# Alternate PSUM banks for the Q transposes in the attention loop, with the waits that guard both banks

A Trainium2 kernel in raw Bass, reviewed for correctness before it was run.

## The reference

~~~python
import numpy as np
import jax
import jax.numpy as jnp
def _softmax(x, axis=-1):
    return jax.nn.softmax(x, axis=axis)
def _gelu(x):
    return jax.nn.gelu(x, approximate=True)
def _silu(x):
    return jax.nn.silu(x)
def _sigmoid(x):
    return jax.nn.sigmoid(x)
def _layernorm(x, axis=-1, eps=1e-05):
    m = jnp.mean(x, axis=axis, keepdims=True)
    v = jnp.var(x, axis=axis, keepdims=True)
    return (x - m) / jnp.sqrt(v + eps)
def _scatter_add(tgt, idx, src, axis=0):
    return tgt.at[idx].add(src)
def _segment_sum(src, seg, n):
    return jax.ops.segment_sum(src, seg, n)
kernel_name = 'mk_prb_d1_jaxref_r8_b76f73'
def setup_inputs(seed: int=0):
    np.random.seed(seed)
    _w = jnp.asarray
    def _L0_attn_setup():
        import jax, jax.numpy as jnp
        import numpy as np
        D_MODEL = 128
        D_STATE = 128
        EXPAND = 2
        HEADDIM = 64
        NGROUPS = 1
        D_INNER = EXPAND * D_MODEL
        NHEADS = D_INNER // HEADDIM
        N_ANGLES = D_STATE // 2 // 2
        CHUNK = 64
        DT_MIN, DT_MAX, DT_FLOOR, A_FLOOR = (0.001, 0.1, 0.0001, 0.0001)
        EPS = 1e-05
        BATCH, SEQLEN = (2, 256)
        def _rope(t, theta):
            na = theta.shape[-1]
            x1, x2, rest = (t[..., :na], t[..., na:2 * na], t[..., 2 * na:])
            c, s = (jnp.cos(theta), jnp.sin(theta))
            return jnp.concatenate([x1 * c - x2 * s, x1 * s + x2 * c, rest], axis=-1)
        def _rmsnorm(t, w):
            var = jnp.mean(t * t, axis=-1, keepdims=True)
            return t * jax.lax.rsqrt(var + EPS) * w
        def _forward(u, W_in, W_out, dt_bias, B_bias, C_bias, B_norm_w, C_norm_w, D):
            b, L, _ = u.shape
            proj = u @ W_in
            sizes = [D_INNER, D_INNER, D_STATE * NGROUPS, D_STATE * NGROUPS, NHEADS, NHEADS, NHEADS, N_ANGLES]
            z, x, Bg, Cg, dd_dt, dd_A, trap, angles = jnp.split(proj, np.cumsum(sizes)[:-1], axis=-1)
            z = z.reshape(b, L, NHEADS, HEADDIM)
            x = x.reshape(b, L, NHEADS, HEADDIM)
            a = jnp.minimum(-jax.nn.softplus(dd_A), -A_FLOOR)
            dt = jax.nn.softplus(dd_dt + dt_bias)
            adt = a * dt
            theta = jnp.cumsum(angles[:, :, None, :] * dt[..., None], axis=1)
            Bn = _rmsnorm(Bg, B_norm_w)
            Cn = _rmsnorm(Cg, C_norm_w)
            K = _rope(Bn[:, :, None, :] + B_bias, theta)
            Q = _rope(Cn[:, :, None, :] + C_bias, theta)
            beta = jax.nn.sigmoid(trap)
            g1 = beta * dt
            dt_prev = jnp.pad(dt[:, :-1], ((0, 0), (1, 0), (0, 0)))
            g2 = (1.0 - beta) * jnp.exp(adt) * dt_prev
            Kp = jnp.pad(K[:, :-1], ((0, 0), (1, 0), (0, 0), (0, 0)))
            xp = jnp.pad(x[:, :-1], ((0, 0), (1, 0), (0, 0), (0, 0)))
            nc = L // CHUNK
            ch = lambda t: t.reshape(b, nc, CHUNK, *t.shape[2:])
            Qc, Kc, Kpc, xc, xpc = (ch(Q), ch(K), ch(Kp), ch(x), ch(xp))
            g1c, g2c, adtc = (ch(g1), ch(g2), ch(adt))
            ell = jnp.cumsum(adtc, axis=2)
            decay = jnp.exp(ell[:, :, :, None, :] - ell[:, :, None, :, :])
            mask = jnp.tril(jnp.ones((CHUNK, CHUNK), bool))
            decay = jnp.where(mask[None, None, :, :, None], decay, 0.0)
            S1 = jnp.einsum('bcihn,bcjhn->bcijh', Qc, Kc) * g1c[:, :, None, :, :] * decay
            S2 = jnp.einsum('bcihn,bcjhn->bcijh', Qc, Kpc) * g2c[:, :, None, :, :] * decay
            y_intra = jnp.einsum('bcijh,bcjhp->bcihp', S1, xc) + jnp.einsum('bcijh,bcjhp->bcihp', S2, xpc)
            dec_end = jnp.exp(ell[:, :, -1:, :] - ell)
            Wsum = jnp.einsum('bcjh,bcjhp,bcjhn->bchpn', g1c * dec_end, xc, Kc) + jnp.einsum('bcjh,bcjhp,bcjhn->bchpn', g2c * dec_end, xpc, Kpc)
            chunk_decay = jnp.exp(ell[:, :, -1, :])
            def step(Hprev, inp):
                wc, cd = inp
                return (cd[:, :, None, None] * Hprev + wc, Hprev)
            H0 = jnp.zeros((b, NHEADS, HEADDIM, D_STATE), u.dtype)
            _, Hprevs = jax.lax.scan(step, H0, (jnp.moveaxis(Wsum, 1, 0), jnp.moveaxis(chunk_decay, 1, 0)))
            Hprevs = jnp.moveaxis(Hprevs, 0, 1)
            y_inter = jnp.einsum('bcihn,bcih,bchpn->bcihp', Qc, jnp.exp(ell), Hprevs)
            y = (y_intra + y_inter).reshape(b, L, NHEADS, HEADDIM)
            y = y + D[None, None, :, None] * x
            y = y * jax.nn.silu(z)
            return y.reshape(b, L, D_INNER) @ W_out
        key = jax.random.key(seed)
        ks = jax.random.split(key, 4)
        d_in_proj = 2 * D_INNER + 2 * D_STATE * NGROUPS + 3 * NHEADS + N_ANGLES
        u = jax.random.normal(ks[0], (BATCH, SEQLEN, D_MODEL), jnp.float32)
        W_in = jax.random.normal(ks[1], (D_MODEL, d_in_proj), jnp.float32) * 0.02
        W_out = jax.random.normal(ks[2], (D_INNER, D_MODEL), jnp.float32) * 0.02
        _dt = jnp.exp(jax.random.uniform(ks[3], (NHEADS,), jnp.float32) * (np.log(DT_MAX) - np.log(DT_MIN)) + np.log(DT_MIN))
        _dt = jnp.maximum(_dt, DT_FLOOR)
        dt_bias = _dt + jnp.log(-jnp.expm1(-_dt))
        return dict(u=u, W_in=W_in, W_out=W_out, dt_bias=dt_bias, B_bias=jnp.ones((NHEADS, D_STATE), jnp.float32), C_bias=jnp.ones((NHEADS, D_STATE), jnp.float32), B_norm_w=jnp.ones((D_STATE,), jnp.float32), C_norm_w=jnp.ones((D_STATE,), jnp.float32), D=jnp.ones((NHEADS,), jnp.float32))
    _L0_attn_in = _L0_attn_setup()
    def _L0_ffn_setup():
        import jax, jax.numpy as jnp
        import numpy as np
        B, N, D, F, E, K = (4, 256, 128, 512, 16, 2)
        EPS = 1e-05
        key = jax.random.key(seed)
        ks = jax.random.split(key, 6)
        scaled = lambda k, shape, fan: jax.random.normal(k, shape, jnp.float32) / np.float32(np.sqrt(fan))
        return {'x': jax.random.normal(ks[0], (B, N, D), jnp.float32), 'Wr': scaled(ks[1], (D, E), D), 'br': jnp.zeros((E,), jnp.float32), 'W1': scaled(ks[2], (E, D, F), D), 'W3': scaled(ks[3], (E, D, F), D), 'W2': scaled(ks[4], (E, F, D), F), 'gamma': jnp.ones((E, D), jnp.float32), 'beta': jnp.zeros((E, D), jnp.float32)}
    _L0_ffn_in = _L0_ffn_setup()
    _d = {'L0_attn_u': _L0_attn_in['u'], 'L0_attn_W_in': _L0_attn_in['W_in'], 'L0_attn_W_out': _L0_attn_in['W_out'], 'L0_attn_dt_bias': _L0_attn_in['dt_bias'], 'L0_attn_B_bias': _L0_attn_in['B_bias'], 'L0_attn_C_bias': _L0_attn_in['C_bias'], 'L0_attn_B_norm_w': _L0_attn_in['B_norm_w'], 'L0_attn_C_norm_w': _L0_attn_in['C_norm_w'], 'L0_attn_D': _L0_attn_in['D'], 'L0_ffn_Wr': _L0_ffn_in['Wr'], 'L0_ffn_br': _L0_ffn_in['br'], 'L0_ffn_W1': _L0_ffn_in['W1'], 'L0_ffn_W3': _L0_ffn_in['W3'], 'L0_ffn_W2': _L0_ffn_in['W2'], 'L0_ffn_gamma': _L0_ffn_in['gamma'], 'L0_ffn_beta': _L0_ffn_in['beta']}
    _x0 = _d['L0_attn_u']
    _d['L0_attn_u'] = jax.random.normal(jax.random.fold_in(jax.random.key(seed), 1), (4, 512, 128), dtype=_x0.dtype)
    del _x0
    return _d
def reference(L0_attn_u, L0_attn_W_in, L0_attn_W_out, L0_attn_dt_bias, L0_attn_B_bias, L0_attn_C_bias, L0_attn_B_norm_w, L0_attn_C_norm_w, L0_attn_D, L0_ffn_Wr, L0_ffn_br, L0_ffn_W1, L0_ffn_W3, L0_ffn_W2, L0_ffn_gamma, L0_ffn_beta):
    def _L0_attn_ref(u, W_in, W_out, dt_bias, B_bias, C_bias, B_norm_w, C_norm_w, D):
        import jax, jax.numpy as jnp
        import numpy as np
        D_MODEL = 128
        D_STATE = 128
        EXPAND = 2
        HEADDIM = 64
        NGROUPS = 1
        D_INNER = EXPAND * D_MODEL
        NHEADS = D_INNER // HEADDIM
        N_ANGLES = D_STATE // 2 // 2
        CHUNK = 64
        DT_MIN, DT_MAX, DT_FLOOR, A_FLOOR = (0.001, 0.1, 0.0001, 0.0001)
        EPS = 1e-05
        BATCH, SEQLEN = (2, 256)
        def _rope(t, theta):
            na = theta.shape[-1]
            x1, x2, rest = (t[..., :na], t[..., na:2 * na], t[..., 2 * na:])
            c, s = (jnp.cos(theta), jnp.sin(theta))
            return jnp.concatenate([x1 * c - x2 * s, x1 * s + x2 * c, rest], axis=-1)
        def _rmsnorm(t, w):
            var = jnp.mean(t * t, axis=-1, keepdims=True)
            return t * jax.lax.rsqrt(var + EPS) * w
        def _forward(u, W_in, W_out, dt_bias, B_bias, C_bias, B_norm_w, C_norm_w, D):
            b, L, _ = u.shape
            proj = u @ W_in
            sizes = [D_INNER, D_INNER, D_STATE * NGROUPS, D_STATE * NGROUPS, NHEADS, NHEADS, NHEADS, N_ANGLES]
            z, x, Bg, Cg, dd_dt, dd_A, trap, angles = jnp.split(proj, np.cumsum(sizes)[:-1], axis=-1)
            z = z.reshape(b, L, NHEADS, HEADDIM)
            x = x.reshape(b, L, NHEADS, HEADDIM)
            a = jnp.minimum(-jax.nn.softplus(dd_A), -A_FLOOR)
            dt = jax.nn.softplus(dd_dt + dt_bias)
            adt = a * dt
            theta = jnp.cumsum(angles[:, :, None, :] * dt[..., None], axis=1)
            Bn = _rmsnorm(Bg, B_norm_w)
            Cn = _rmsnorm(Cg, C_norm_w)
            K = _rope(Bn[:, :, None, :] + B_bias, theta)
            Q = _rope(Cn[:, :, None, :] + C_bias, theta)
            beta = jax.nn.sigmoid(trap)
            g1 = beta * dt
            dt_prev = jnp.pad(dt[:, :-1], ((0, 0), (1, 0), (0, 0)))
            g2 = (1.0 - beta) * jnp.exp(adt) * dt_prev
            Kp = jnp.pad(K[:, :-1], ((0, 0), (1, 0), (0, 0), (0, 0)))
            xp = jnp.pad(x[:, :-1], ((0, 0), (1, 0), (0, 0), (0, 0)))
            nc = L // CHUNK
            ch = lambda t: t.reshape(b, nc, CHUNK, *t.shape[2:])
            Qc, Kc, Kpc, xc, xpc = (ch(Q), ch(K), ch(Kp), ch(x), ch(xp))
            g1c, g2c, adtc = (ch(g1), ch(g2), ch(adt))
            ell = jnp.cumsum(adtc, axis=2)
            decay = jnp.exp(ell[:, :, :, None, :] - ell[:, :, None, :, :])
            mask = jnp.tril(jnp.ones((CHUNK, CHUNK), bool))
            decay = jnp.where(mask[None, None, :, :, None], decay, 0.0)
            S1 = jnp.einsum('bcihn,bcjhn->bcijh', Qc, Kc) * g1c[:, :, None, :, :] * decay
            S2 = jnp.einsum('bcihn,bcjhn->bcijh', Qc, Kpc) * g2c[:, :, None, :, :] * decay
            y_intra = jnp.einsum('bcijh,bcjhp->bcihp', S1, xc) + jnp.einsum('bcijh,bcjhp->bcihp', S2, xpc)
            dec_end = jnp.exp(ell[:, :, -1:, :] - ell)
            Wsum = jnp.einsum('bcjh,bcjhp,bcjhn->bchpn', g1c * dec_end, xc, Kc) + jnp.einsum('bcjh,bcjhp,bcjhn->bchpn', g2c * dec_end, xpc, Kpc)
            chunk_decay = jnp.exp(ell[:, :, -1, :])
            def step(Hprev, inp):
                wc, cd = inp
                return (cd[:, :, None, None] * Hprev + wc, Hprev)
            H0 = jnp.zeros((b, NHEADS, HEADDIM, D_STATE), u.dtype)
            _, Hprevs = jax.lax.scan(step, H0, (jnp.moveaxis(Wsum, 1, 0), jnp.moveaxis(chunk_decay, 1, 0)))
            Hprevs = jnp.moveaxis(Hprevs, 0, 1)
            y_inter = jnp.einsum('bcihn,bcih,bchpn->bcihp', Qc, jnp.exp(ell), Hprevs)
            y = (y_intra + y_inter).reshape(b, L, NHEADS, HEADDIM)
            y = y + D[None, None, :, None] * x
            y = y * jax.nn.silu(z)
            return y.reshape(b, L, D_INNER) @ W_out
        return _forward(u, W_in, W_out, dt_bias, B_bias, C_bias, B_norm_w, C_norm_w, D)
    def _L0_ffn_ref(x, Wr, br, W1, W3, W2, gamma, beta):
        import jax, jax.numpy as jnp
        import numpy as np
        B, N, D, F, E, K = (4, 256, 128, 512, 16, 2)
        EPS = 1e-05
        b, n, d = x.shape
        e = Wr.shape[1]
        xf = x.reshape(-1, d)
        logits = xf @ Wr + br
        probs = jax.nn.softmax(logits, axis=-1)
        vals, idx = jax.lax.top_k(probs, K)
        w = vals / vals.sum(axis=-1, keepdims=True)
        combine = jnp.zeros((xf.shape[0], e), x.dtype)
        for k in range(K):
            combine = combine + w[:, k:k + 1] * jax.nn.one_hot(idx[:, k], e, dtype=x.dtype)
        out = jnp.zeros_like(xf)
        for ei in range(e):
            h = jax.nn.silu(xf @ W1[ei]) * (xf @ W3[ei])
            y = h @ W2[ei]
            mu = y.mean(axis=-1, keepdims=True)
            var = ((y - mu) ** 2).mean(axis=-1, keepdims=True)
            y = (y - mu) * jax.lax.rsqrt(var + EPS) * gamma[ei] + beta[ei]
            out = out + combine[:, ei:ei + 1] * y
        return out.reshape(b, n, d)
    x = L0_attn_u
    xn = _layernorm(x, axis=-1)
    x = x + _L0_attn_ref(xn, L0_attn_W_in, L0_attn_W_out, L0_attn_dt_bias, L0_attn_B_bias, L0_attn_C_bias, L0_attn_B_norm_w, L0_attn_C_norm_w, L0_attn_D) + _L0_ffn_ref(xn, L0_ffn_Wr, L0_ffn_br, L0_ffn_W1, L0_ffn_W3, L0_ffn_W2, L0_ffn_gamma, L0_ffn_beta)
    return x
_drawn_inputs = setup_inputs
def setup_inputs(seed=0):
    import zlib
    import numpy as np
    out = dict(_drawn_inputs(seed))
    spreads = {'L0_attn_B_bias': (1.0, 0.6),
     'L0_attn_C_bias': (1.0, 0.6),
     'L0_attn_B_norm_w': (1.0, 0.6),
     'L0_attn_C_norm_w': (1.0, 0.6),
     'L0_attn_D': (1.0, 0.6),
     'L0_ffn_br': (0.0, 0.1),
     'L0_ffn_gamma': (1.0, 0.2),
     'L0_ffn_beta': (0.0, 0.1)}
    factors = {}
    for name, (base, spread) in spreads.items():
        noise = np.random.default_rng([zlib.crc32(name.encode()), seed]).standard_normal(out[name].shape)
        drawn = base * np.exp(spread * noise) if base else spread * noise
        out[name] = jnp.asarray(drawn.astype(out[name].dtype))
    for name, factor in factors.items():
        out[name] = (out[name] * factor).astype(out[name].dtype)
    return out
~~~

## The kernel before

This version passed the check below.

Parts that the change does not touch are left out, as marked.

~~~python
import concourse.bass as bass
from concourse import mybir
from contextlib import ExitStack
def build(nc, A_u, A_Win, A_Wout, A_dtb, A_Bb, A_Cb, A_Bw, A_Cw, A_D, A_Wr, A_br, A_W1, A_W3, A_W2,
          A_gamma, A_beta, A_out):
    fp32, bf16, fp16, i32 = mybir.dt.float32, mybir.dt.bfloat16, mybir.dt.float16, mybir.dt.int32
    ALU = mybir.AluOpType
    ACT = mybir.ActivationFunctionType
    X = mybir.AxisListType.X
    P = 128
    NBATCH, SEQ, DM = A_u.shape
    NT = NBATCH * SEQ // P
    TB = SEQ // P
    T = NT * P
    NH, DS = A_Bb.shape
    DI = A_Wout.shape[0]
    HD = DI // NH
    NA = (A_Win.shape[1] - 2 * DI - 2 * DS - 3 * NH)
    NE, _, F = A_W1.shape
    FC = F // P
    TOPK = 2
    NQ = TOPK * NT
    ZX, BC = 2 * DI, 2 * DS
    NARROW = 3 * NH + NA + NE
    WIDE = ZX + BC
    H = P // 2
    HALVES = (TOPK * T - NE) // H + NE
    NFULL = TOPK * T // P
    NMIX = NE // 2
    assert HALVES - 2 * NFULL <= 2 * NMIX
    NB = NFULL + NMIX
    NU = NFULL + 2 * NMIX
    DUMP = 1 + TOPK * T
    NRES = DUMP + NB * P
    SETS = 4
    HALF = 3
    SLOTS = 2 * HALF
    FIVE, MIXED = 5, 2
    assert T <= 2048 and NA == 32
    assert NB == FIVE * NMIX and 2 * NB == FIVE * NT
    PRE = 8480
    RESTS = 7
    WARM = 6
    WARM_ROUTING = 3
    ARMS = (4, 5, 7)
    THETA = (4, 5, 7, 3)
    ARMS_READ = (7, 8, 6, 0)
    CUT = (0, 1, 3, 2)
    Z_BANKS = (6, 7, 2, 3, 4, 5, 6, 7)
    EPS = 1e-5
    A_FLOOR = 1e-4
    SUMMED = 8
    ROWS = ((8, 10), (10, 12), (12, 14), (14, 16))
    MAGIC = 1.5 * 2.0 ** 23
    INV_2PI = 0.15915494309189535
    TWO_PI = 6.2831845
    HALF_PI = 1.5707963267948966
    TINY = 1e-37
    NEG = -1e30
    xn_dram = nc.dram_tensor("xn_dram", [T, DM], fp32, kind="Internal").ap()
    l_dram = nc.dram_tensor("l_dram", [NT, NH * P], fp32, kind="Internal").ap()
    e_dram = nc.dram_tensor("e_dram", [NT, NH * P], fp32, kind="Internal").ap()
    res_dram = nc.dram_tensor("res_dram", [NRES, DM], fp32, kind="Internal").ap()
    ctx = ExitStack()
    with ctx:
        def sb(name, shape, dt=fp32):
            return ctx.enter_context(nc.sbuf_tensor(name, shape, dt))
        def sem(name):
            return ctx.enter_context(nc.semaphore(name))
        def sems(name, n):
            return [sem(f"{name}{j}") for j in range(n)]
        bank = [ctx.enter_context(nc.psum_tensor(f"bank{i}", [P, 512], fp32)) for i in range(8)]
        w_up = sb("w_up", [P, SETS, 2, F])
# ... lines 74 to 82 left out
        dskip = sb("dskip", [P, NH])
        ident = sb("ident", [P, P])
        iota_e = sb("iota_e", [P, NE])
        mhalf = sb("mhalf", [P, NT])
# ... lines 87 to 101 left out
        rms = sb("rms", [P, 2])
        kq = sb("kq", [P, 2, NH, DS])
        ang = sb("ang", [P, NH * NA])
        trig = sb("trig", [P, 2, NH, NA])
        rot = sb("rot", [P, 4, 2, NH, NA])
        flat_rot = rot[:, :, :, :, :].rearrange("p r q h n -> p (r q h n)")
        kqT = sb("kqT", [P, 2, NH * P])
        sd = sb("sd", [P, NH, P])
        bn_kq = sd[:, 0:2, :]
# ... lines 111 to 138 left out
        def scratch(shape, dt=fp32):
# ... lines 140 to 142 left out
            flat = pre[:, :]
            words = n if dt not in (bf16, fp16) else (n + 1) // 2
            v = flat[:, used[0]:used[0] + words]
            used[0] += words
# ... lines 147 to 150 left out
            if len(shape) == 4:
                v = v.rearrange("p (a b c) -> p a b c", b=shape[2], c=shape[3])
            return v
        low = scratch([P, P])
        ones = scratch([P, P])
# ... lines 156 to 218 left out
        both_h = scratch([P, NT, NE], bf16)
        lane_h = (kqT[:, :, :].rearrange("p q c -> p (q c)").bitcast(fp16).rearrange("p (t l) -> p t l", l=P),
                  flat_rot.bitcast(fp16).rearrange("p (t l) -> p t l", l=P))
        row_h = blk[:, :, :].rearrange("p s d -> p (s d)")[:, 0:NQ * NB // 2].bitcast(fp16)\
            .rearrange("p (q b) -> p q b", b=NB)
        cut_ = [kq[:, q, :, :].rearrange("p h n -> p (h n)") for q in range(2)]
        assert used[0] <= PRE, used[0]
        x_in = sems("x_in", NBATCH)
# ... lines 227 to 229 left out
        l_in, e_in = sems("l_in", len(ROWS)), sems("e_in", 2)
        consts_set, later_set, pool_step, dve_step, act_step = (sem(n) for n in (
            "consts_set", "later_set", "pool_step", "dve_step", "act_step"))
        var_ready, rstd_ready, xnA_ready, xnV_ready, xnT_psum, xnT_ready, nar_psum, nar_ready = (sem(n) for n in (
            "var_ready", "rstd_ready", "xnA_ready", "xnV_ready", "xnT_psum", "xnT_ready", "nar_psum", "nar_ready"))
        spt_ready, spe_ready, spu_ready, spl_ready, spr_ready, bete_ready, bet1_ready = (sem(n) for n in (
            "spt_ready", "spe_ready", "spu_ready", "spl_ready", "spr_ready", "bete_ready", "bet1_ready"))
        adt_ready, L_psum, L_exp, L_copied, lrow_ready, erow_ready, bet_ready, betn_psum, omb_ready, turns_ready, theta_psum, theta_ready = (
            sem(n) for n in ("adt_ready", "L_psum", "L_exp", "L_copied", "lrow_ready", "erow_ready", "bet_ready", "betn_psum", "omb_ready",
                             "turns_ready", "theta_psum", "theta_ready"))
        top_in, top_out, both_ready, pos_psum, hot_ready, perm_psum, expert_ready, expert_psum, dtp_ready = (sem(n) for n in (
            "top_in", "top_out", "both_ready", "pos_psum", "hot_ready", "perm_psum", "expert_ready", "expert_psum",
            "dtp_ready"))
        pos_used, gidx_ready, sidx_ready, blk_e_ready = (sem(n) for n in (
            "pos_used", "gidx_ready", "sidx_ready", "blk_e_ready"))
        z_psum, z_ready, turns_cut, lg_read, tot_psum = (sem(n) for n in (
            "z_psum", "z_ready", "turns_cut", "lg_read", "tot_psum"))
        g_ready, lng_ready, wstate_ready, lnw_ready, rows_cut, arm_psum, decay_ready, own_ready, decay_done = (
            sem(n) for n in ("g_ready", "lng_ready", "wstate_ready", "lnw_ready", "rows_cut", "arm_psum", "decay_ready", "own_ready",
                             "decay_done"))
        names = ("x_psum bc_psum sq_done ms_ready rms_ready k0_ready q0_ready ang_ready"
                 " trig_ready xd_ready rot_dve rot_pool k_rot kT_psum qT_psum kT_ready qT_ready"
                 " score_psum sd_ready x_ready xs_ready gate_ready qs_ready inter_psum intra_psum state_psum bcw_ready"
                 " state_dec state_ready y_ready out_psum acc_done")
        s = {n: sem(n) for n in names.split()}
        fnames = ("blkT_psum blkT_ready h1_psum h3_psum gl_ready hm_ready y_psum"
                  " st_ready mv_ready ve_ready rstd_ready yc_ready res_ready turned_psum turned")
        f = {n: sem("f_" + n) for n in fnames.split()}
        blk_in, gam_in, res_out = sems("f_blk_in", SLOTS), sems("f_gam_in", SLOTS), sems("f_res_out", SLOTS)
        up_in, w2_in = sems("f_up_in", SETS), sems("f_w2_in", SETS)
        res_in = sems("res_in", 4)
        second_ready, fin_ready, fin_step, out_done = (sem(n) for n in (
            "second_ready", "fin_ready", "fin_step", "out_done"))
        PARTS = (0, 4, 9, 13, NT)
        BY_ACT = (0, 1)
        block = ctx.enter_context(nc.Block())
        def bc(ap, n, k):
            v = ap.unsqueeze(k + 1)
            shape = list(v.shape)
            shape[k + 1] = n
            return v.to_broadcast(shape)
        def nth(b, of):
            return b // of + 1
        def exists(b):
            return 0 <= b < NB
        def mixed(b):
            return 0 <= b < NB and b % FIVE == MIXED
        def mixes(b):
            return max(0, (b + FIVE - 1 - MIXED) // FIVE)
        def entry(b):
            return NFULL + mixes(b) if mixed(b) else b - mixes(b)
        def sets(b):
            u = b + mixes(b)
            return (u, u + 1) if mixed(b) else (u,)
        def user(u):
            return [b for b in range(NB) if u in sets(b)][0]
        def expert(u):
            b = user(u)
            return NFULL + 2 * mixes(b) + u - sets(b)[0] if mixed(b) else entry(b)
        def gammas(b):
            return sum(64 if mixed(c) else 32 for c in range(b % SLOTS, b + 1, SLOTS))
        def again(eng, sem_, v):
            if v > 0:
                eng.wait_ge(sem_, v)
        def blocks_of(t):
            b0 = FIVE * (t // 2) + 2 * (t % 2)
            return list(range(b0, b0 + 2 + t % 2))
        def weave(iteration):
            for t in range(NT + 1):
                iteration(t, t < NT, t > 0, (blocks_of(t) + [None])[0:3])
        def wait_xn(eng, t):
            b = t // TB
            if b in BY_ACT:
                eng.wait_ge(xnA_ready, BY_ACT.index(b) * TB + t % TB + 1)
            else:
                eng.wait_ge(xnV_ready, (b - len(BY_ACT)) * TB + t % TB + 1)
        @block.sync
        def _(sp_):
# ... lines 308 to 329 left out
            def load(u):
# ... lines 331 to 338 left out
                again(sp_, f["res_ready"], b - SLOTS + 1)
                lo, hi = (part * H, (part + 1) * H) if mixed(b) else (0, P)
                for v, w in ((gam, A_gamma), (shift_y, A_beta)):
                    sp_.dma_start(v[lo:hi, b % SLOTS, :], w[bass.ds(e, 1), :].to_broadcast([hi - lo, DM]))\
# ... lines 343 to 362 left out
            for t in range(NT):
                for b in blocks_of(t):
                    if t >= 2 and b == blocks_of(t)[0]:
                        load_row(t)
                    for u in sets(b):
# ... lines 368 to 386 left out
        def _(pool):
            g = nc.gpsimd
            n = [0]
            def link(ins):
                n[0] += 1
                ins.then_inc(pool_step, 1)
                pool.wait_ge(pool_step, n[0])
            for m, v in ((ident, 0.0), (ones, 1.0), (tri, 1.0), (low, 1.0), (shift, 0.0), (wrap, 0.0),
                         (mhalf, -0.5), (ident_h, 0.0), (ones_h, 1.0), (tri_h, 1.0), (half_pi, HALF_PI)):
                last = g.memset(m[:, :], v)
            g.memset(neg_h[:, :, :], 0.0)
            link(g.iota(iota_e[:, :], [[1, NE]], base=0, channel_multiplier=0, allow_small_or_imprecise_dtypes=True))
            for m, cmp, fill, b0, cm, step in (
                    (ident, ALU.not_equal, 1.0, 0, 1, -1), (ident_h, ALU.not_equal, 1.0, 0, 1, -1),
                    (tri, ALU.is_ge, 0.0, 0, -1, 1), (tri_h, ALU.is_ge, 0.0, 0, -1, 1),
                    (low, ALU.is_gt, 0.0, 0, 1, -1), (shift, ALU.not_equal, 1.0, -1, 1, -1),
# ... lines 403 to 407 left out
            for b in range(NBATCH):
                c = slice(b * TB, (b + 1) * TB)
                pool.wait_ge(var_ready, b + 1)
                if b in BY_ACT:
                    link(g.tensor_tensor(rx[:, c], vx[:, c], mhalf[:, c], ALU.pow))
                    g.tensor_tensor(nmr[:, c], negm[:, c], rx[:, c], ALU.mult).then_inc(rstd_ready, 1)
                else:
                    g.tensor_tensor(rx[:, c], vx[:, c], mhalf[:, c], ALU.pow).then_inc(rstd_ready, 1)
            g.iota(at_full, [[0, 1]], base=0, channel_multiplier=1, allow_small_or_imprecise_dtypes=True)
# ... lines 417 to 478 left out
            def gather(b):
                if not exists(b):
                    return
                again(pool, f["blkT_psum"], b - SLOTS + 1)
                g.indirect_dma_start(out=blk[:, b % SLOTS, :], out_offset=None, in_=xn_dram,
# ... lines 484 to 494 left out
            def rot_sine(t):
# ... lines 496 to 499 left out
                sn = bc(trig[:, 0, :, :], 2, 0)
                x1, x2 = kq[:, :, :, 0:NA], kq[:, :, :, NA:2 * NA]
                g.tensor_tensor(rot[:, 1], x2, sn, ALU.mult).then_inc(s["rot_pool"], 1)
                g.tensor_tensor(rot[:, 3], x1, sn, ALU.mult).then_inc(s["rot_pool"], 1)
# ... lines 504 to 512 left out
            def weigh_q(t):
                pool.wait_ge(s["qT_ready"], t + 1)
                pool.wait_ge(e_in[t % 2], 16 * (t // 2 + 1))
                again(pool, s["inter_psum"], t)
                g.tensor_tensor(qs[:, :], kqT[:, 1, :], e_row[:, t % 2, :], ALU.mult).then_inc(s["qs_ready"], 1)
            def finish(b):
                if not exists(b):
                    return
                pool.wait_ge(f["ve_ready"], b + 1)
                again(pool, f["res_ready"], b)
                g.tensor_tensor(rstd[:, :], mv[:, 1:2], mhalf[:, 0:1], ALU.pow).then_inc(f["rstd_ready"], 1)
            def store(b):
                if not exists(b):
                    return
                pool.wait_ge(f["res_ready"], b + 1)
                g.indirect_dma_start(out=res_dram, in_=res[:, b % HALF, :], in_offset=None,
                                     out_offset=bass.IndirectOffsetOnAxis(ap=sidx[:, entry(b):entry(b) + 1], axis=0))\
                    .then_inc(res_out[b % SLOTS], 16)
            def iteration(t, first, second, blocks):
                b0, b1, b2 = blocks
                if b0 is not None:
                    finish(b0 - 2)
                if first and t > 0:
                    rms_pow(t)
                if b0 is not None:
                    gather(b0 + SLOTS)
                if first and t > 0:
                    rot_sine(t)
                if b0 is not None:
# ... lines 542 to 554 left out
            weave(iteration)
        @block.tensor
        def _(pe):
            m = nc.tensor.matmul
            pe.wait_ge(consts_set, 8)
            for _ in range(WARM):
                m(bank[7][:, :], ones_h[:, :], neg_h[:, :, :].rearrange("p h i -> p (h i)"), start=True, stop=True)
            per = NT // 2
            for b in range(NBATCH + 1):
                if b < NBATCH:
                    for j in range(TB):
                        t = b * TB + j
                        wait_xn(pe, t)
                        nc.tensor.transpose(bank[b][:, j * P:(j + 1) * P], xrow[:, t, :], ident[:, :])\
                            .then_inc(xnT_psum, 1)
                        if b < 2:
# ... lines 571 to 595 left out
            W = NT * NH
# ... lines 597 to 636 left out
                if k == TOPK - 1:
                    last.then_inc(perm_psum, 1)
            def project_x(t):
                again(pe, s["x_ready"], t)
                again(pe, s["xs_ready"], t)
                again(pe, s["xd_ready"], t)
                m(bank[0][:, 0:DI], xnT[:, t * P:(t + 1) * P], w_in[:, DI:2 * DI], start=True, stop=True)\
                    .then_inc(s["x_psum"], 1)
            def project_bc(t):
                again(pe, s["state_ready"], t - 1)
                m(bank[1][:, 0:BC], xnT[:, t * P:(t + 1) * P], w_in[:, ZX:WIDE], start=True, stop=True)\
                    .then_inc(s["bc_psum"], 1)
            for t in range(SUMMED):
                sum_decays(t)
            sum_turns(0)
            pe.wait_ge(pos_used, 1)
            project_x(0)
            project_bc(0)
            invert(0)
            pe.wait_ge(expert_ready, 1)
            pe.wait_ge(omb_ready, 1)
            nc.tensor.transpose(bank[3][0:1, 0:NU], full_n[0:NU], ident[0:NU, 0:NU]).then_inc(expert_psum, 1)
            sum_turns(1)
            sum_turns(2)
            invert(1)
            sum_turns(3)
            def turn_kq(t):
                pe.wait_ge(s["k_rot"], 2 * (t + 1))
                if t == 0:
                    pe.wait_ge(lrow_ready, 1)
                    pe.wait_ge(theta_ready, CUT.index(3) + 1)
                again(pe, s["sd_ready"], t)
                for h in range(NH):
                    last = nc.tensor.transpose(bank[2][:, h * P:(h + 1) * P], kq[:, 0, h, :], ident[:, :])
                last.then_inc(s["kT_psum"], 1)
                again(pe, s["y_ready"], t)
                for h in range(NH):
                    last = nc.tensor.transpose(bank[3][:, h * P:(h + 1) * P], kq[:, 1, h, :], ident[:, :])
                last.then_inc(s["qT_psum"], 1)
            def state_product(t):
                pe.wait_ge(s["xs_ready"], t + 1)
                again(pe, s["state_ready"], t)
                for h in range(NH):
                    last = m(bank[1][:, DI + h * HD:DI + (h + 1) * HD], kq[:, 0, h, :], xs_w[:, h, :],
                             start=True, stop=True)
                last.then_inc(s["state_psum"], 1)
            def scores(u):
                pe.wait_ge(s["kT_ready"], u + 1)
                pe.wait_ge(s["qT_ready"], u + 1)
                for h in range(NH):
                    last = m(bank[2][:, h * P:(h + 1) * P], kqT[:, 0, h * P:(h + 1) * P],
                             kqT[:, 1, h * P:(h + 1) * P], start=True, stop=True)
                last.then_inc(s["score_psum"], 1)
            def inter(u):
                again(pe, s["acc_done"], u)
                pe.wait_ge(s["xd_ready"], u + 1)
                for c in range(2):
                    m(bank[3][:, c * P:(c + 1) * P], x_d[:, u % 2, 2 * c:2 * c + 2, :].rearrange("p h d -> p (h d)"),
                      ident[:, :], is_transpose=True, start=(c == 0), stop=False)
                again(pe, s["state_ready"], u)
                pe.wait_ge(s["qs_ready"], u + 1)
                for h in range(NH):
                    lo, c = h % 2 * HD, h // 2 * P
                    last = m(bank[3][lo:lo + HD, c:c + P], state[:, h, :], qs[:, h * P:(h + 1) * P],
                             start=False, stop=False)
                last.then_inc(s["inter_psum"], 1)
            def intra(u):
                pe.wait_ge(s["sd_ready"], u + 1)
                pe.wait_ge(s["x_ready"], u + 1)
                for h in range(NH):
                    lo, c = h % 2 * HD, h // 2 * P
                    last = m(bank[3][lo:lo + HD, c:c + P], x_w[:, u % 2, h, :], sd[:, h, :], start=False,
                             stop=(h >= NH - 2))
                last.then_inc(s["intra_psum"], 1)
            def project_out(u):
                pe.wait_ge(s["y_ready"], u + 1)
                if u + 1 < NT:
                    pe.wait_ge(s["qT_ready"], u + 2)
                for c in range(2):
                    last = m(bank[3][:, 0:DM], yT[:, c * P:(c + 1) * P], w_out[:, c, :], start=(c == 0), stop=(c == 1))
                last.then_inc(s["out_psum"], 1)
            def turn_block(b):
                if exists(b):
                    pe.wait_ge(blk_in[b % SLOTS], 16 * nth(b, SLOTS))
                    again(pe, f["blkT_ready"], b)
                    again(pe, f["turned"], mixes(b - 2))
                    nc.tensor.transpose(bank[6][:, 0:P], blk[:, b % SLOTS, :], ident[:, :])\
                        .then_inc(f["blkT_psum"], 1)
            def up(b, n, out, done):
                if mixed(b):
                    for c in range(2):
                        lo, hi = c * F // 2, (c + 1) * F // 2
                        for k, u in enumerate(sets(b)):
                            last = m(bank[out][k * H:(k + 1) * H, lo:hi], blkT[:, b % 2, k * H:(k + 1) * H],
                                     w_up[:, u % SETS, n, lo:hi], start=True, stop=True)
                else:
                    u = sets(b)[0]
                    for c in range(FC):
                        last = m(bank[out][:, c * P:(c + 1) * P], w_up[:, u % SETS, n, c * P:(c + 1) * P],
                                 blkT[:, b % 2, :], start=True, stop=True)
                last.then_inc(f[done], 1)
            def rise(b):
                if exists(b):
                    pe.wait_ge(f["blkT_ready"], b + 1)
                    for u in sets(b):
                        pe.wait_ge(up_in[u % SETS], 32 * nth(u, SETS))
                    again(pe, f["gl_ready"], b)
                    up(b, 0, 4, "h1_psum")
                    again(pe, f["hm_ready"], b)
                    up(b, 1, 5, "h3_psum")
            def turn_h(b):
                if mixed(b):
                    pe.wait_ge(f["hm_ready"], b + 1)
                    pe.wait_ge(f["blkT_ready"], min(b + 3, NB))
                    for c in range(FC):
                        last = nc.tensor.transpose(bank[6][:, c * P:(c + 1) * P], hm[:, b % 2, c * P:(c + 1) * P],
                                                   ident[:, :])
                    last.then_inc(f["turned_psum"], 1)
            def down(b):
                if not exists(b):
                    return
                pe.wait_ge(f["hm_ready"], b + 1)
                for u in sets(b):
                    pe.wait_ge(w2_in[u % SETS], 16 * nth(u, SETS))
                again(pe, f["yc_ready"], b)
                if b == 0:
                    pe.wait_ge(theta_ready, NBATCH)
                if mixed(b):
                    pe.wait_ge(f["turned"], mixes(b) + 1)
                for c in range(FC):
                    if mixed(b):
                        for k, u in enumerate(sets(b)):
                            last = m(bank[7][k * H:(k + 1) * H, 0:DM], hT[:, c * P + k * H:c * P + (k + 1) * H],
                                     w2[:, u % SETS, c, :], start=(c == 0), stop=(c == FC - 1))
                    else:
                        u = sets(b)[0]
                        last = m(bank[7][:, 0:DM], hm[:, b % 2, c * P:(c + 1) * P], w2[:, u % SETS, c, :],
                                 start=(c == 0), stop=(c == FC - 1))
                last.then_inc(f["y_psum"], 1)
            def iteration(t, first, second, blocks):
                b0, b1, b2 = blocks
                begins, ends_ = t == 0, t == NT
                if begins:
# ... lines 780 to 790 left out
                if t >= 2:
                    project_out(t - 2)
                if first and not begins:
                    project_bc(t)
                if b0 is not None and not begins:
                    rise(b0)
                    turn_h(b0 - 1)
                if second:
                    scores(t - 1)
                if b0 is not None and not ends_ and not begins:
                    down(b0 - 1)
                    turn_block(b0 + 2)
# ... lines 803 to 808 left out
                if b1 is not None:
                    down(b1 - 1)
                    turn_block(b1 + 2)
                if first and not begins:
                    turn_kq(t)
                if b2 is not None:
# ... lines 815 to 823 left out
        def _(act):
            a = nc.scalar.activation
            nc.scalar.preload_act_table_set("natural_log_exp_and_others")
            for b in range(NBATCH):
# ... lines 828 to 833 left out
                if b:
                    act.wait_ge(xnT_psum, TB * b)
                    a(xnT[:, (b - 1) * SEQ:b * SEQ], bank[b - 1][:, :], ACT.Copy).then_inc(xnT_ready, 1)
            act.wait_ge(xnT_psum, TB * NBATCH)
            a(xnT[:, (NBATCH - 1) * SEQ:], bank[NBATCH - 1][:, :], ACT.Copy).then_inc(xnT_ready, 1)
            per = NT // 2
            for q in range(2):
                act.wait_ge(lg_read, q + 1)
                a(nar[:, q * per:(q + 1) * per, :].rearrange("p t c -> p (t c)"), bank[4 + q][:, 0:per * NARROW],
                  ACT.Copy).then_inc(nar_ready, 1)
            act.wait_ge(nar_ready, 2)
            a(bet_e, nar[:, :, 2 * NH:3 * NH], ACT.Exp, scale=-1.0).then_inc(bete_ready, 1)
# ... lines 846 to 853 left out
            for q in range(2 * NBATCH):
                act.wait_ge(z_psum, q + 1)
                b, c = q // 2, q % 2
                a(gate[:, c, b * SEQ:(b + 1) * SEQ], bank[Z_BANKS[q]][:, :], ACT.Copy).then_inc(z_ready, 1)
            act.wait_ge(top_in, 1)
            a(e2, m2, ACT.Exp).then_inc(top_out, 1)
# ... lines 860 to 863 left out
            a(eL[:, :, :, :].rearrange("p a t h -> p (a t h)"), bank[2][:, 0:3 * NT * NH], ACT.Exp)\
                .then_inc(L_exp, 1)
            a(L_s.rearrange("p t h -> p (t h)"), bank[2][:, 0:NT * NH], ACT.Copy).then_inc(L_copied, 1)
            a(lrow[0:NT * NH, :], bank[2][0:NT * NH, 3 * NT * NH:3 * NT * NH + P], ACT.Copy).then_inc(lrow_ready, 1)
            act.wait_ge(g_ready, 1)
            a(lnG, gmax, ACT.Ln).then_inc(lng_ready, 1)
            act.wait_ge(lrow_ready, 1)
            a(erow[0:NT * NH, :], lrow[0:NT * NH, :], ACT.Exp).then_inc(erow_ready, 1)
            first_trig = trig[:, 0, :, :].rearrange("p h n -> p (h n)")
            def squares(t):
                act.wait_ge(s["bc_psum"], t + 1)
                again(act, s["k_rot"], 2 * t)
                for n in range(2):
                    a((ang[:, :], first_trig)[n] if t == 0 else flat_rot[:, n * DS:(n + 1) * DS], bank[1][:, n * DS:(n + 1) * DS], ACT.Square,
                      accum_out=ms[:, n:n + 1]).then_inc(s["sq_done"], 1)
            act.wait_ge(lnw_ready, 1)
            for t in range(NT):
                if t == SUMMED + 4:
                    squares(0)
                if t >= SUMMED:
                    act.wait_ge(rows_cut, t + 1 - SUMMED)
                else:
                    act.wait_ge(arm_psum, t + 1)
                for h in range(NH):
                    d_h = decay[:, t, h * P:(h + 1) * P]
                    last = a(d_h, d_h if t >= SUMMED else bank[ARMS[t % 3]][:, h * P:(h + 1) * P], ACT.Exp,
                             bias=lnw[:, t, h:h + 1])
                last.then_inc(decay_ready, 1)
            def sines(t):
                act.wait_ge(theta_ready, (1, 2, NBATCH, NBATCH)[t // TB])
                act.wait_ge(s["sq_done"], 2 * (t + 1) if t == 0 else 2 * t)
                a(ang[:, :], theta[:, t, :], ACT.Abs).then_inc(s["ang_ready"], 1)
                again(act, s["k_rot"], 2 * t)
                again(act, s["rot_pool"], 2 * t)
                a(trig[:, 0, :, :].rearrange("p h n -> p (h n)"), theta[:, t, :], ACT.Sin, scale=TWO_PI)
                act.wait_ge(s["ang_ready"], t + 1)
                a(trig[:, 1, :, :].rearrange("p h n -> p (h n)"), ang[:, :], ACT.Sin, scale=-TWO_PI,
                  bias=half_pi[:, 0:1]).then_inc(s["trig_ready"], 1)
            def out_kq(t):
                act.wait_ge(s["kT_psum"], t + 1)
                a(kqT[:, 0, :], bank[2][:, :], ACT.Copy).then_inc(s["kT_ready"], 1)
                act.wait_ge(s["qT_psum"], t + 1)
                a(kqT[:, 1, :], bank[3][:, :], ACT.Copy).then_inc(s["qT_ready"], 1)
            def weigh(t):
                act.wait_ge(s["x_psum"], t + 1)
                if t == 0:
                    act.wait_ge(wstate_ready, 1)
                again(act, s["state_psum"], t)
                for h in range(NH):
                    last = a(xs_w[:, h, :], bank[0][:, h * HD:(h + 1) * HD], ACT.Copy,
                             scale=wstate[:, t, h:h + 1])
                last.then_inc(s["xs_ready"], 1)
            def gates(t):
                tile = gate[:, :, t * P:(t + 1) * P]
                a(tile, tile, ACT.Silu).then_inc(s["gate_ready"], 1)
                again(act, s["inter_psum"], t - 1)
                for h in range(NH):
                    last = a(x_d[:, t % 2, h, :], bank[0][:, h * HD:(h + 1) * HD], ACT.Copy, scale=dskip[:, h:h + 1])
                last.then_inc(s["xd_ready"], 1)
                again(act, s["intra_psum"], t - 1)
                a(x_w[:, t % 2, :, :].rearrange("p h d -> p (h d)"), bank[0][:, 0:DI], ACT.Copy)\
                    .then_inc(s["x_ready"], 1)
            def out_block(b):
                if exists(b):
                    act.wait_ge(f["blkT_psum"], b + 1)
                    again(act, f["h3_psum"], b - 1)
                    a(blkT[:, b % 2, :], bank[6][:, 0:P], ACT.Copy).then_inc(f["blkT_ready"], 1)
            def silu(b):
                if exists(b):
                    act.wait_ge(f["h1_psum"], b + 1)
                    again(act, f["hm_ready"], b)
                    a(gl, bank[4][:, :], ACT.Silu).then_inc(f["gl_ready"], 1)
            def out_h(b):
                if mixed(b):
                    act.wait_ge(f["turned_psum"], mixes(b) + 1)
                    again(act, f["y_psum"], b - FIVE + 1)
                    a(hT[:, :], bank[6][:, :], ACT.Copy).then_inc(f["turned"], 1)
            def iteration(t, first, second, blocks):
                b0, b1, b2 = blocks
# ... lines 943 to 959 left out
                for b in (b0, b1):
                    if b is not None:
                        if not (begins and b is b0):
                            out_block(b + 1)
                            silu(b)
                        out_h(b - 1)
                if b2 is not None:
                    out_block(b2 + 1)
                if first and not begins:
                    out_kq(t)
                if b2 is not None:
                    silu(b2)
            weave(iteration)
            def weigh_results(q):
                act.wait_ge(res_in[q], 16 * TOPK)
                for t in range(PARTS[q], PARTS[q + 1]):
                    second = decay[:, :, :].rearrange("p t c -> p (t c)")[:, T + t * DM:T + (t + 1) * DM]
                    last = a(second, second, ACT.Copy, scale=wtop[:, 1, t:t + 1])
                last.then_inc(second_ready, 1)
            for q in range(4):
                weigh_results(q)
        @block.vector
        def _(dve):
# ... lines 983 to 991 left out
            def of(b):
                return slice(b * TB, (b + 1) * TB)
            def moments(b):
                dve.wait_ge(x_in[b], 16)
# ... lines 996 to 1100 left out
            def cut_turns(b):
                sums, done = bank[THETA[b]], CUT.index(b)
                dve.wait_ge(theta_psum, b + 1)
                cut = turns[:, b * TB:(b + 1) * TB, :].rearrange("p j c -> p (j c)") if b >= 2 else cut_[b]
                ts(cut, sums[:, :], MAGIC, -MAGIC, ALU.add, ALU.add).then_inc(turns_cut, 1)
                dve.wait_ge(turns_cut, done + 1)
# ... lines 1107 to 1117 left out
            def norm_kq(t):
# ... lines 1119 to 1123 left out
                for q, done in enumerate(("k0_ready", "q0_ready")):
                    stt(kq[:, q], bc(bn_kq[:, q, :], NH, 0), rms[:, q:q + 1], bias_kq[:, q], ALU.mult, ALU.add)\
                        .then_inc(s[done], 1)
            def weigh_bc(t):
# ... lines 1128 to 1131 left out
            def rot_cosine(t):
# ... lines 1133 to 1135 left out
                cs = bc(trig[:, 1, :, :], 2, 0)
                x1, x2 = kq[:, :, :, 0:NA], kq[:, :, :, NA:2 * NA]
                tt(rot[:, 0], x1, cs, ALU.mult).then_inc(s["rot_dve"], 1)
                tt(rot[:, 2], x2, cs, ALU.mult).then_inc(s["rot_dve"], 1)
            def rotate(t):
                dve.wait_ge(s["rot_dve"], 2 * (t + 1))
                dve.wait_ge(s["rot_pool"], 2 * (t + 1))
                x1, x2 = kq[:, :, :, 0:NA], kq[:, :, :, NA:2 * NA]
                tt(x1, rot[:, 0], rot[:, 1], ALU.subtract).then_inc(s["k_rot"], 1)
                tt(x2, rot[:, 2], rot[:, 3], ALU.add).then_inc(s["k_rot"], 1)
# ... lines 1146 to 1163 left out
            def gate_y(u):
# ... lines 1165 to 1167 left out
                tt(yT[:, :].rearrange("p (c i) -> p c i", i=P), bank[3][:, 0:DI].rearrange("p (c i) -> p c i", i=P),
                   gate[:, :, u * P:(u + 1) * P], ALU.mult).then_inc(s["y_ready"], 1)
            def add_out(u):
                dve.wait_ge(s["out_psum"], u + 1)
                tt(acc[:, u, :], acc[:, u, :], bank[3][:, 0:DM], ALU.add).then_inc(s["acc_done"], 1)
            def product(b):
                if not exists(b):
                    return
                dve.wait_ge(f["h3_psum"], b + 1)
                dve.wait_ge(f["gl_ready"], b + 1)
                again(dve, f["y_psum"], b - 1)
                tt(hm[:, b % 2, :], gl, bank[5][:, :], ALU.mult).then_inc(f["hm_ready"], 1)
            def norm_y(b):
                if not exists(b):
                    return
                dve.wait_ge(f["y_psum"], b + 1)
                v.bn_stats(st6[:, :], bank[7][:, 0:DM]).then_inc(f["st_ready"], 1)
# ... lines 1185 to 1193 left out
            def shift_block(b):
                if not exists(b):
                    return
                old = b - HALF
                dve.wait_ge(f["rstd_ready"], b + 1)
# ... lines 1199 to 1203 left out
            def iteration(t, first, second, blocks):
# ... lines 1205 to 1223 left out
                if t >= 2:
                    add_out(t - 2)
                if first and not begins:
                    mean_square(t)
                    weigh_bc(t)
# ... lines 1229 to 1235 left out
                if second:
                    mask(t - 1)
                if b1 is not None and first:
                    norm_y(b1 - 2)
                if begins:
                    diagonal(0)
                elif first:
                    rot_cosine(t)
                if first and not begins:
                    rotate(t)
                if second and first:
                    fade(t - 1)
                    carry(t - 1)
                if second:
                    gate_y(t - 1)
                if b1 is not None and first:
                    shift_block(b1 - 2)
                    product(b1)
# ... lines 1254 to 1277 left out
_INS = ['L0_attn_u', 'L0_attn_W_in', 'L0_attn_W_out', 'L0_attn_dt_bias', 'L0_attn_B_bias', 'L0_attn_C_bias',
        'L0_attn_B_norm_w', 'L0_attn_C_norm_w', 'L0_attn_D', 'L0_ffn_Wr', 'L0_ffn_br', 'L0_ffn_W1', 'L0_ffn_W3',
        'L0_ffn_W2', 'L0_ffn_gamma', 'L0_ffn_beta']
def kernel(**inputs):
# ... lines 1282 to 1287 left out
    for name in _INS:
        a = _np.ascontiguousarray(inputs[name])
        arrays[f"in_{name}_dram"] = a
        args.append(nc.dram_tensor(f"in_{name}_dram", a.shape, _mybir.dt.from_np(a.dtype), kind="ExternalInput").ap())
    u = inputs['L0_attn_u']
    out = nc.dram_tensor("out_0_dram", tuple(u.shape), _mybir.dt.float32, kind="ExternalOutput").ap()
    build(nc, *args, out)
    r = _run(nc, [arrays], core_ids=[0])
    return r.results[0]["out_0_dram"]
~~~

## The change

Bank 3 carries the Q transposes, the intra/inter accumulation and the output projection, so each tile's Q transposes wait for the previous tile's gating. The change sends the Q transposes of even tiles after the first to bank 4, which is idle between the SiLU of that iteration's last block and the next mixed block's up-projection. The Q transposes then wait on `gl_ready` instead of `y_ready`. `project_out` keeps its `qT_ready` wait only where bank 3 was used, and the mixed block's `rise` gains one for bank 4.

~~~diff
--- before.py
+++ after.py
@@ -261,8 +261,10 @@
         second_ready, fin_ready, fin_step, out_done = (sem(n) for n in (
             "second_ready", "fin_ready", "fin_step", "out_done"))
         PARTS = (0, 4, 9, 13, NT)
         BY_ACT = (0, 1)
+        def q_bank(t):
+            return bank[4] if t > 0 and t % 2 == 0 else bank[3]
         block = ctx.enter_context(nc.Block())
         def bc(ap, n, k):
             v = ap.unsqueeze(k + 1)
             shape = list(v.shape)
@@ -668,11 +670,14 @@
                 again(pe, s["sd_ready"], t)
                 for h in range(NH):
                     last = nc.tensor.transpose(bank[2][:, h * P:(h + 1) * P], kq[:, 0, h, :], ident[:, :])
                 last.then_inc(s["kT_psum"], 1)
-                again(pe, s["y_ready"], t)
+                if t > 0 and t % 2 == 0:
+                    pe.wait_ge(f["gl_ready"], blocks_of(t)[1] + 1)
+                else:
+                    again(pe, s["y_ready"], t)
                 for h in range(NH):
-                    last = nc.tensor.transpose(bank[3][:, h * P:(h + 1) * P], kq[:, 1, h, :], ident[:, :])
+                    last = nc.tensor.transpose(q_bank(t)[:, h * P:(h + 1) * P], kq[:, 1, h, :], ident[:, :])
                 last.then_inc(s["qT_psum"], 1)
             def state_product(t):
                 pe.wait_ge(s["xs_ready"], t + 1)
                 again(pe, s["state_ready"], t)
@@ -709,9 +714,9 @@
                              stop=(h >= NH - 2))
                 last.then_inc(s["intra_psum"], 1)
             def project_out(u):
                 pe.wait_ge(s["y_ready"], u + 1)
-                if u + 1 < NT:
+                if u % 2 == 0:
                     pe.wait_ge(s["qT_ready"], u + 2)
                 for c in range(2):
                     last = m(bank[3][:, 0:DM], yT[:, c * P:(c + 1) * P], w_out[:, c, :], start=(c == 0), stop=(c == 1))
                 last.then_inc(s["out_psum"], 1)
@@ -740,8 +745,10 @@
                     pe.wait_ge(f["blkT_ready"], b + 1)
                     for u in sets(b):
                         pe.wait_ge(up_in[u % SETS], 32 * nth(u, SETS))
                     again(pe, f["gl_ready"], b)
+                    if mixed(b):
+                        again(pe, s["qT_ready"], 2 * mixes(b) + 1)
                     up(b, 0, 4, "h1_psum")
                     again(pe, f["hm_ready"], b)
                     up(b, 1, 5, "h3_psum")
             def turn_h(b):
@@ -902,9 +909,9 @@
             def out_kq(t):
                 act.wait_ge(s["kT_psum"], t + 1)
                 a(kqT[:, 0, :], bank[2][:, :], ACT.Copy).then_inc(s["kT_ready"], 1)
                 act.wait_ge(s["qT_psum"], t + 1)
-                a(kqT[:, 1, :], bank[3][:, :], ACT.Copy).then_inc(s["qT_ready"], 1)
+                a(kqT[:, 1, :], q_bank(t)[:, :], ACT.Copy).then_inc(s["qT_ready"], 1)
             def weigh(t):
                 act.wait_ge(s["x_psum"], t + 1)
                 if t == 0:
                     act.wait_ge(wstate_ready, 1)
~~~

## The check

The check is the build for the chip, then a run in the instruction-level simulator with its race detector on. The run must end, and the outputs must be finite and agree with the reference within bounds. The ways it can end:

A. it passes
B. a data race: two accesses to the same memory (SBUF, PSUM or DRAM) that nothing orders, a PSUM bank conflict among them
C. a semaphore race: a wait that different increments can meet, or an increment or clear that is not ordered with a wait and can change what the wait sees
D. deadlock or hang: instructions wait on each other for ever, whether the build finds the cycle, the simulator stops, or the run times out
E. NaN or inf turns up in an output or on the way
F. wrong values: finite, but they differ from the reference by more than the check allows
G. a read of memory that was never written or still holds another tile's data, or an access out of bounds
H. the build refuses the kernel: no space, an operand or instruction that the hardware rules do not allow, or a check of the builder such as low-precision accumulation
I. the chip stops the program with an error

## The review, before the run

Sizes: NT = 16, NB = 40. Even t owns blocks 5k and 5k+1; odd t owns 5k+2 (mixed), 5k+3 and 5k+4. `q_bank(t)` is bank 4 for t = 2, 4, …, 14 and bank 3 otherwise.

**Bank 4, entry (least trusted).** After the opening iteration, the loop's other users are `up(b, 0, 4, "h1_psum")` on PE and `silu(b)` on ACT.
- Before the Q transposes, PE waits `gl_ready >= blocks_of(t)[1] + 1`. At t=2 the blocks are 5 and 6, so the value is 7, meaning silu(6) is complete.
- This needs `rise(b1)` before `turn_kq(t)` in PE order, and that call sits in left-out lines. `down(b1 - 1)` stands just before `turn_kq`, and rise-then-down is the visible pattern for b0.
- For even t, b2 is None. In the old code `out_kq(t)` followed silu(b1) on ACT, and the next iteration's `project_out` waited on it. So `rise(b1)` had to lie inside the iteration, and the six left-out lines before `down(b1 - 1)` are the natural place.

**Bank 4, exit.** No `rise` should follow an even `turn_kq(t)` until iteration t+1's b0 = 5k+2, which is always mixed.
- `mixes(5k+2) = (5k+4)//5 = k`, so the wait is `qT_ready >= 2k+1`. With t = 2k that is exactly `out_kq(t)`.
- Check: b=7 waits for 3 and b=37 waits for 15. b=2 waits for 1, which is harmless because tile 0 used bank 3.
- The wait precedes `up(b, 0, 4, …)`, so PE cannot write the bank during ACT's copy. The Trainium skill's PSUM page makes any such overlap in one bank and quadrant an error.

**Bank 3.**
- `project_out(u)` for even u waits `qT_ready >= u+2`, the odd tile u+1 that used bank 3. u=14 waits for 16, which is reached.
- Odd u needs no Q wait, since tile u+1 is in bank 4 (u=15 has no next tile). It still waits `y_ready >= u+1`, so `gate_y(u)` has finished reading.
- `inter(u)` for odd u follows `acc_done >= u`, hence project_out(u-1), which waited for `qT_ready >= u+1`. For u=0, `scores(0)` waits on qT_ready.
- Odd `turn_kq(t)` keeps `y_ready >= t`.

**Orders the removed waits used to carry.**
- `kqT[:, 1]` is rewritten by `out_kq(t)`. Its readers are scores(t-1) and Pool's `weigh_q(t-1)`. PE passes scores(t-1), then inter(t-1), which waits on `qs_ready`, before turn_kq(t). `qT_psum` therefore still covers both. Inter must precede turn_kq because the old y_ready wait would otherwise have deadlocked.
- Bank 1: `project_bc(t)` may now run before out_kq(t-1). `squares(t-1)` and `weigh_bc(t-1)` lead to rotate(t-1), and PE waited on `k_rot` in turn_kq(t-1). `state_ready` is unchanged.
- `state_product(t)` has its own xs_ready and state_ready waits. `yT` is ordered by y_ready and out_psum.
- `trig`, `ang` and `rot` are guarded by `k_rot` and `rot_pool`. `x_d` and `x_w` use inter_psum and intra_psum.

**Deadlock.**
- turn_kq(t) now needs silu(b1), which needs `hm_ready >= b1`, i.e. product(b0). DVE runs that before product(b1), and the visible order puts it before gate_y(t-1), which the old turn_kq already required.
- ACT's `out_block(b1 + 1)` needs turn_block(b0+2), issued earlier on PE.
- ACT reaches silu(b1) before `out_kq(t)`, so PE and ACT do not wait on each other.
- The mixed `rise` waits on an ACT copy whose producer was issued an iteration earlier. The old project_out waited for the same copy sooner in that iteration.
- b=2 waits on out_kq(0), which belongs to the opening iteration.

**Semaphores.** In the visible code `gl_ready` and `qT_ready` are each incremented only by ACT, once per block and once per tile, with monotone thresholds and no clears.

**Shapes and numerics.** Bank 4 is [P, 512] fp32 like bank 3. All four 128-column transposes are written before the copy. The next `up` overwrites with `start=True`, so no old Q values leak into h1. The arithmetic is unchanged. `q_bank` and `blocks_of` are in scope for both engines.

Chances: A 89, B 4, C 1, D 4, E 0, F 1, G 0.5, H 0.5, I 0.
Forecast: A.

## The result

The version passed the check. It also gave the right result on a Trainium2 chip.

## An earlier try

An earlier version of this change failed with a data race:

~~~text
PsumBankConflict: PSUM bank conflict (core 0): Activation READ(bank4) and the earlier PE WRITE(bank4) both use PSUM bank 4, partitions 0-31, and nothing orders them: the earlier instruction is PE instruction #209 and engine Activation is only synchronized with PE instructions through #204. Two engines may not access one 2048-byte PSUM bank within the same 32-partition quadrant at the same time, reads included and whether or not their bytes overlap (here partitions 0-127 on PE and 0-127 on Activation): the bank is one single-ported RAM per partition and the hardware does not arbitrate. On trn2 the NEFF runs to completion and NRT reports TRAINIUM_NC_ERROR_TYPE_PSUM_COLLISION (NRT_EXEC_COMPLETED_WITH_ERR, code 1004), a colliding read can return corrupted data and a colliding Activation or DVE write is mostly dropped; measured for every pairing of a PE write, an Activation read or write and a DVE read or write in one block, clean across quadrants and across banks. Order the two with a semaphore wait, or put them on different banks. (neuron-cc's scheduler fences such pairs, in a pass concourse does not run; Tile serializes the accesses to each PSUM bank.)
[cut]
~~~

From that version to this one:

~~~diff
--- before.py
+++ after.py
@@ -257,19 +257,19 @@
         f = {n: sem("f_" + n) for n in fnames.split()}
         blk_in, gam_in, res_out = sems("f_blk_in", SLOTS), sems("f_gam_in", SLOTS), sems("f_res_out", SLOTS)
         up_in, w2_in = sems("f_up_in", SETS), sems("f_w2_in", SETS)
         res_in = sems("res_in", 4)
         second_ready, fin_ready, fin_step, out_done = (sem(n) for n in (
             "second_ready", "fin_ready", "fin_step", "out_done"))
         PARTS = (0, 4, 9, 13, NT)
         BY_ACT = (0, 1)
         def q_bank(t):
-            return bank[4] if t % 2 == 0 else bank[3]
+            return bank[4] if t > 0 and t % 2 == 0 else bank[3]
         block = ctx.enter_context(nc.Block())
         def bc(ap, n, k):
             v = ap.unsqueeze(k + 1)
             shape = list(v.shape)
             shape[k + 1] = n
             return v.to_broadcast(shape)
         def nth(b, of):
             return b // of + 1
         def exists(b):
@@ -665,22 +665,22 @@
             def turn_kq(t):
                 pe.wait_ge(s["k_rot"], 2 * (t + 1))
                 if t == 0:
                     pe.wait_ge(lrow_ready, 1)
                     pe.wait_ge(theta_ready, CUT.index(3) + 1)
                 again(pe, s["sd_ready"], t)
                 for h in range(NH):
                     last = nc.tensor.transpose(bank[2][:, h * P:(h + 1) * P], kq[:, 0, h, :], ident[:, :])
                 last.then_inc(s["kT_psum"], 1)
-                if t % 2 == 0:
-                    pe.wait_ge(f["gl_ready"], blocks_of(t)[1] + 1 if t > 0 else 1)
+                if t > 0 and t % 2 == 0:
+                    pe.wait_ge(f["gl_ready"], blocks_of(t)[1] + 1)
                 else:
-                    pe.wait_ge(s["y_ready"], t)
+                    again(pe, s["y_ready"], t)
                 for h in range(NH):
                     last = nc.tensor.transpose(q_bank(t)[:, h * P:(h + 1) * P], kq[:, 1, h, :], ident[:, :])
                 last.then_inc(s["qT_psum"], 1)
             def state_product(t):
                 pe.wait_ge(s["xs_ready"], t + 1)
                 again(pe, s["state_ready"], t)
                 for h in range(NH):
                     last = m(bank[1][:, DI + h * HD:DI + (h + 1) * HD], kq[:, 0, h, :], xs_w[:, h, :],
                              start=True, stop=True)
@@ -741,19 +741,19 @@
                                  blkT[:, b % 2, :], start=True, stop=True)
                 last.then_inc(f[done], 1)
             def rise(b):
                 if exists(b):
                     pe.wait_ge(f["blkT_ready"], b + 1)
                     for u in sets(b):
                         pe.wait_ge(up_in[u % SETS], 32 * nth(u, SETS))
                     again(pe, f["gl_ready"], b)
                     if mixed(b):
-                        pe.wait_ge(s["qT_ready"], 2 * mixes(b) + 1)
+                        again(pe, s["qT_ready"], 2 * mixes(b) + 1)
                     up(b, 0, 4, "h1_psum")
                     again(pe, f["hm_ready"], b)
                     up(b, 1, 5, "h3_psum")
             def turn_h(b):
                 if mixed(b):
                     pe.wait_ge(f["hm_ready"], b + 1)
                     pe.wait_ge(f["blkT_ready"], min(b + 3, NB))
                     for c in range(FC):
                         last = nc.tensor.transpose(bank[6][:, c * P:(c + 1) * P], hm[:, b % 2, c * P:(c + 1) * P],
~~~

## Which parts matter

Each of these was run through the same check:

- the change without its part at lines 672 to 674 (from `again(pe, s["y_ready"], t)`) of the kernel before: gave wrong values ("output 0 (4, 512, 128): relative error 1.166e-01 (under 2e-2 is asked for); farthest at (1, 298, 5): 0.15830537676811218 for 1.6266701221466064")
- the change without its part at lines 906 to 906 (from `a(kqT[:, 1, :], bank[3][:, :], ACT.Copy).then_inc(s["qT_ready"], 1)`) of the kernel before: failed with a data race ("PsumBankConflict: PSUM bank conflict (core 0): Activation READ(bank3) and the earlier PE WRITE(bank3) both use PSUM bank 3, partitions 0-31, and nothing orders them: the earlier instruction is PE instruction #356 and engine Activation is only synchronized with PE instructions through #349. Two engines may not access one 2048-byte PSUM bank within the same 32-partition quadrant at the same time, reads included and whether or not their bytes overlap (here partitions 0-127 on PE and 0-127 on Activation): the bank is one single-ported RAM per partition and t")

## Why

The change splits one PSUM hand-over by tile parity. It holds because writer, reader and each bank's next writer follow the same rule.

**Writer and reader name the same bank.** PE transposes into `q_bank(t)[:, h * P:(h + 1) * P]`, and ACT copies `q_bank(t)[:, :]` after waiting on `qT_psum`. The two runs with a part left out show that both halves are needed.
- With the old wait and bank 3 restored in `turn_kq`, ACT still read bank 4 for even tiles, and the output had a relative error of 1.166e-01. The farthest element, (1, 298, 5), is token 512 + 298 = 810, in tile 6, an even tile. By the code, bank 4 then held an h1 product instead of Q.
- With the old read of bank 3 restored in `out_kq`, the detector reported ACT READ(bank3) against a PE write. By the code, ACT's read of bank 3 on an even tile has no protection, because `project_out(u)` for odd u no longer waits for `qT_ready`.

**Entry to bank 4.** For t=2 the blocks are 5 and 6, and PE waits `gl_ready` >= 7, so `silu(6)` has read the bank. In PE code order `rise(b1)` must stand before `turn_kq(t)`. Otherwise PE would wait for a SiLU whose h1 it had not yet issued. Those lines are left out, and the finished run rules that order out. On ACT, `silu(b1)` visibly stands before `out_kq(t)`.

**Exit from bank 4.** The next writer of bank 4 after an even tile t = 2k with k >= 1 is `rise(5k+2)`, a mixed block. There `mixes` gives (5k+4)//5 = k, so `again(pe, s["qT_ready"], 2 * mixes(b) + 1)` waits for 2k+1, which is exactly `out_kq(2k)`. Block 7 waits for 3 and block 37 for 15. None of that block's other visible waits covers this copy: `gl_ready` >= b and `blkT_ready` >= b+1 are both signalled by ACT before `out_kq(2k)`. Dropping the line should give a bank conflict (not run).

**Why tile 0 stays in bank 3.** In the earlier try `q_bank(0)` was bank 4, and ACT READ(bank4) met a PE WRITE(bank4). The only differences in behaviour up to the passing version are tile 0's bank and its wait, since the other edits turn `wait_ge` into `again` on values that stay above zero. The mixed wait protects a copy only if a mixed block is the next writer. The likely offender is `rise(1)`, an ordinary block with no `qT_ready` wait. The opening iteration is left out, so the exact instruction is not settled.

**Bank 3.** For even u, `project_out(u)` waits `qT_ready` >= u+2, the copy of odd tile u+1. For u=14 that is 16, which is reached. For odd u the next Q, where there is one, is in bank 4, and `y_ready` >= u+1 suffices. Taking the other parity would make u=15 wait for 17 of 16 increments (not run). The odd `turn_kq(t)` keeps its `y_ready` wait.

**Rewriting `kqT[:, 1]`.** Even tiles lose the `y_ready` wait. `scores(t-1)` and `inter(t-1)`, which waits on `qs_ready`, still precede `turn_kq(t)` on PE: the old wait would have deadlocked in any other order. `qT_psum` therefore still covers both readers.

The evidence does not settle whether each new wait is needed by itself. The entry wait was removed only together with the bank, and neither the mixed wait nor the `project_out` condition was left out alone. No timing is shown.

## On a chip

The version also gave the right result on a Trainium2 chip, so on that run's inputs the version was correct there; other timings and other inputs stay open. The Trainium skill's PSUM page says that a colliding read near the edge of the overlap can return wrong data without the error being raised, so a clean run alone does not prove the order. The waits in the code and the detector's pass carry that claim.

## The review in hindsight

The forecast was right. The deciding step was the count at bank 4's exit: "`mixes(5k+2) = (5k+4)//5 = k`, so the wait is `qT_ready >= 2k+1`. With t = 2k that is exactly `out_kq(t)`." The check that the dropped `y_ready` wait had covered `kqT[:, 1]` and that PE order still did so was also sound. It placed `rise(b1)` before `turn_kq` by arguing from the old code's waits, and the run agrees.

Two small flaws remain. It said that no `rise` should follow an even `turn_kq(t)` until the next mixed block, without asking why `q_bank` excludes tile 0. The earlier try shows that, with these waits, the exception is needed. It noted that block 2's wait "is harmless because tile 0 used bank 3".

It also limited bank 4's users to the loop. The prologue uses that bank too, through `ARMS`, `THETA` and `Z_BANKS`. The change adds nothing there, because the first new write comes at t=2 behind `gl_ready` >= 7, but the review did not say so.

## What to carry to other kernels

When a hand-over moves to another PSUM bank on some trips, change writer and reader by one rule. Then list the new bank's previous reader and its next writer for every trip, the first included: the earlier try failed only through tile 0. A wait placed in one kind of next writer protects the copy only where that kind really comes next. For each wait dropped, name what else it ordered and find the line that still orders it.
